# A change to a kernel

A Trainium2 kernel in raw Bass. Each change is traced through the code before it is run; then its result is given, and at the end why.

## The inputs

From the reference program:

~~~python
kernel_name = 'mk_adj_resnorm_d2_adj_768_4b7732'
~~~

The reference program's inputs, by name, type and shape:

~~~text
x: float32 [128, 64, 768]
adj: bool [128, 64, 64]
L0_gnn_W: float32 [12, 768, 64]
L0_gnn_b: float32 [64]
L0_gnn_w_src: float32 [12, 64, 1]
L0_gnn_w_dst: float32 [12, 64, 1]
L0_gnn_H_w: float32 [768, 768]
L0_gnn_H_b: float32 [768]
L1_gnn_Wq: float32 [768, 768]
L1_gnn_bq: float32 [768]
L1_gnn_Wk: float32 [768, 768]
L1_gnn_bk: float32 [768]
L1_gnn_Wv: float32 [768, 768]
L1_gnn_bv: float32 [768]
L1_gnn_Wf: float32 [768, 768]
L1_gnn_bf: float32 [768]
~~~

## The kernel

This version passes the check below. Parts that the changes do not touch are left out, as marked.

~~~python
from contextlib import ExitStack
import concourse.bass as bass
from concourse import mybir
F32 = mybir.dt.float32
F32R = mybir.dt.float32r
U8 = mybir.dt.uint8
U16 = mybir.dt.uint16
I32 = mybir.dt.int32
ALU = mybir.AluOpType
ACT = mybir.ActivationFunctionType
AX_X = mybir.AxisListType.X
P = 128
NODES = 64
D = 768
KC = D // P
HALF = D // 2
HEADS0, E0 = 12, 64
HEADS1, E1 = 6, 128
SCALE1 = float(1.0 / (E1 ** 0.5))
LEAKY = 0.2
MASKED0 = -999.0
MASKED1 = -9000000000000000.0
EPS = 1e-5
RSQRT_SEED = float(0x5F3759DF)
GT = 2
GN = GT * P
def banks(ps):
    return ps[:, :, 0:HALF]
def per_head(sb, heads):
    return sb.rearrange("p (a m) -> p a m", a=heads)
def over(col, heads, n):
    return col.unsqueeze(2).to_broadcast([col.shape[0], heads, n])
def rsqrt_seed(dve, var, v, y, seed, eps, done):
    done(dve.tensor_scalar(v, var, eps, None, ALU.add))
    done(dve.tensor_single_scalar(seed, v.bitcast(I32), 1, ALU.arith_shift_right))
    done(dve.tensor_scalar(y.bitcast(I32), seed, -1.0, RSQRT_SEED, ALU.mult, ALU.add))
def rsqrt_round(dve, v, y, q, r, done):
    done(dve.tensor_tensor(q, y, y, ALU.mult))
    done(dve.tensor_tensor(q, q, v, ALU.mult))
    done(dve.tensor_scalar(r, q, 0.375, -1.25, ALU.mult, ALU.add))
    done(dve.tensor_tensor(r, r, q, ALU.mult))
    done(dve.scalar_tensor_tensor(out=y, in0=r, scalar=1.875, in1=y, op0=ALU.add, op1=ALU.mult))
RSQRT_STEPS = 13
def product(pe, out, left, right):
    terms = [(c, a, b) for c in range(KC) for a, b in ((0, 0), (0, 1), (1, 0))]
    for n, (c, a, b) in enumerate(terms):
        ins = pe.matmul(out, left[a][c], right[b][c], start=(n == 0), stop=(n == len(terms) - 1))
    return ins
def identity(pool, ident, ones, sem_ones, sem_ident):
    pool.wait_ge(sem_ones, 1)
    pool.affine_select(out=ident, in_=ones, compare_op=ALU.is_equal, fill=0.0, base=0,
                       pattern=[[-1, P]], channel_multiplier=1).then_inc(sem_ident, 1)
def two_graph_layers(nc, x, adj, W0, b0, w_src, w_dst, H_t, H_b, Wq, bq, Wk, bk, Wv, bv, Wf, bf, out):
    NT = x.shape[0] // P
    NG = x.shape[0] // GN
    HB = HEADS0 // 2
    EW = E0 + 1
    BLK = 512
    PAIRS = HEADS1 // 2
    PN = 2 * GT
    EARLY = 6
    PREFETCH = 14
    feat_rows = nc.dram_tensor("feat_scratch", list(x.shape), F32).ap()
    gate_rows = nc.dram_tensor("gate_scratch", list(x.shape), F32).ap()
    dst_rows = nc.dram_tensor("dst_scratch", [2, P * HEADS0], F32).ap()
    def tiles(a):
        return a.rearrange("(t p) d -> t p d", p=P)
    def groups(a):
        return a.rearrange("(g t p) d -> g p t d", t=GT, p=P)
    x_t, adj_t, feat_t, gate_t = tiles(x), tiles(adj), tiles(feat_rows), tiles(gate_rows)
    x_g, adj_g, out_g = groups(x), groups(adj), groups(out)
    with ExitStack() as ctx:
        def sem(name):
            return ctx.enter_context(nc.semaphore(name))
        base = -(-nc.sbuf_base // 32) * 32
        def at(offset, name, shape, dt=F32):
            return nc.alloc_sbuf_tensor_at(name, shape, dt, offset=base + offset)
        MAT = KC * D * 4
        wq_hi, wq_lo, wk_hi, wk_lo = (at(n * MAT, name, [P, KC, D], F32R)
                                      for n, name in enumerate(("wq_hi", "wq_lo", "wk_hi", "wk_lo")))
        w0_hi = at(4 * MAT, "w0_hi", [P, KC, 2 * D], F32R)
        w0_lo = at(6 * MAT, "w0_lo", [P, KC, 2 * D], F32R)
        wv_hi, wv_lo, wf_hi, wf_lo = (at((4 + n) * MAT, name, [P, KC, D], F32R)
                                      for n, name in enumerate(("wv_hi", "wv_lo", "wf_hi", "wf_lo")))
        w0_raw = at(6 * MAT, "w0_raw", [P, KC, 2 * D])
        wq_raw, wk_raw, wv_raw, wf_raw = (at(n * MAT, name, [P, KC, D])
# ... lines 87 to 89 left out
        BOTH = 8 * MAT
# ... lines 91 to 96 left out
        S = BOTH + 800 + GT * D * 4
# ... lines 98 to 118 left out
        not_adj = at(S + 55648, "not_adj", [P, 2, NODES], U8)
        dst = at(S + 55776, "dst", [P, HEADS0])
        src = at(S + 55840, "src", [P, 2, HEADS0])
        neg_max = at(S + 55936, "neg_max", [P, HEADS0])
        row_inv = at(S + 56000, "row_inv", [P, 2, HB])
        masked = at(S + 56064, "masked", [P, 1])
        b_less1 = at(S + 56096, "b_less1", [P, E0])
        x1T_hi = at(S, "x1T_hi", [P, KC, GN], F32R)
        x1T_lo = at(S + 6144, "x1T_lo", [P, KC, GN], F32R)
        qT = at(S + 12288, "qT", [P, 2, 2, GN])
        kT = at(S + 16384, "kT", [P, 2, GN])
        mask = at(S + 18432, "mask", [P, GT, NODES])
        adj1_u8 = at(S + 18944, "adj1_u8", [P, 2, GT, NODES], U8)
        scores_sb = at(S + 19200, "scores_sb", [P, PN, NODES])
        bq_col, bk_col, bv_col = (at(S + 20224 + 32 * n, name, [P, HEADS1])
                                  for n, name in enumerate(("bq_col", "bk_col", "bv_col")))
        neg_max1, row_sum1, row_inv1 = (at(S + 20320 + 32 * n, name, [P, PN])
                                        for n, name in enumerate(("neg_max1", "row_sum1", "row_inv1")))
        probs1T = at(S + 20416, "probs1T", [P, 2, PN, P])
        feat_in = at(S + 24512, "feat_in", [P, D])
        gate_in = at(S + 27584, "gate_in", [P, D])
        x_odd = at(S + 30656, "x_odd", [P, GT, D])
        v_tok = at(S + 36800, "v_tok", [P, GT, D])
        cT_hi = at(S + 42944, "cT_hi", [P, KC, GN], F32R)
        cT_lo = at(S + 49088, "cT_lo", [P, KC, GN], F32R)
        bf_all = at(S + 55232, "bf_all", [P, D])
        x1_tok = [x_even, x_odd]
        with ExitStack() as banks0:
            ps_hg = banks0.enter_context(nc.psum_tensor("ps_hg", [P, 3 * BLK], F32))
            ps_t = banks0.enter_context(nc.psum_tensor("ps_t", [P, 2, BLK], F32))
            ps_pv = banks0.enter_context(nc.psum_tensor("ps_pv", [P, 2, BLK], F32))
        ps_k, ps_s, ps_pt, ps_c, ps_a0, ps_a1, ps_a2, ps_q = (
            ctx.enter_context(nc.psum_tensor(name, [P, BLK], F32))
            for name in ("ps_k", "ps_s", "ps_pt", "ps_c", "ps_a0", "ps_a1", "ps_a2", "ps_q"))
        ps_a = [ps_a0, ps_a1, ps_a2]
        ps_x = [ps_q, ps_k, ps_s]
        ps_ctx = [ps_c, ps_c, ps_pt]
        v_order = [0, 2, 1, 3]
        v_bank = [0, 1, 2, 0]
        o_bank = [1, 2, 0, 1]
        memsets, ident_ok, fixed = (sem(n) for n in ("memsets", "ident_ok", "fixed"))
        b_in, Hb_in, wdst_in, wsrc_in = (sem(n) for n in ("b_in", "Hb_in", "wdst_in", "wsrc_in"))
        w0_in = [sem(f"w0_in{n}") for n in range(2 * KC)]
        w0_rounded, w0_ready = sem("w0_rounded"), sem("w0_ready")
        x_in, xT_done, split_done, turned, joined, hi_done, lo_done = (
            sem(n) for n in ("x_in", "xT_done", "split_done", "turned", "joined", "hi_done", "lo_done"))
        adj_in = [sem(f"adj_in{s}") for s in range(4)]
        h_done, g_done, pt_done, pv_done = (sem(n) for n in ("h_done", "g_done", "pt_done", "pv_done"))
        tanh_done, h_copied, mask_done, thdst_done, thsrc_done, dst_done, src_done = (
            sem(n) for n in ("tanh_done", "h_copied", "mask_done", "thdst_done", "thsrc_done", "dst_done", "src_done"))
        dst_stored, dst_in = sem("dst_stored"), sem("dst_in")
        sum_done, leaky_done, masked_done, max_done, shift_done, exp_done, ptc_done = (
            sem(n) for n in ("sum_done", "leaky_done", "masked_done", "max_done", "shift_done", "exp_done", "ptc_done"))
        inv_done, att_done, relu_done, eexp_done, elu_done = (
            sem(n) for n in ("inv_done", "att_done", "relu_done", "eexp_done", "elu_done"))
        z_done, gate_done, feat_stored, gate_stored = (
            sem(n) for n in ("z_done", "gate_done", "feat_stored", "gate_stored"))
        w1_in = [sem(f"w1_in{n}") for n in range(4 * KC)]
        w1_rounded, w1_ready = sem("w1_rounded"), sem("w1_ready")
        cols_in, bf_in, bd_zero = (sem(n) for n in ("cols_in", "bf_in", "bd_zero"))
        x1_in = [sem(f"x1_in{s}") for s in range(2)]
        adj1_in = [sem(f"adj1_in{s}") for s in range(2)]
        stored = [sem(f"stored{s}") for s in range(2)]
        fg_first = [sem(f"fg_first{t}") for t in range(GT)]
        fg_in, delta_done, gated_done, mixed = (sem(n) for n in ("fg_in", "delta_done", "gated_done", "mixed"))
        in_stat, in_mv, in_newton, x1_ready = (sem(n) for n in ("in_stat", "in_mv", "in_newton", "x1_ready"))
        x1T_done, x1hi_done, x1lo_done = (sem(n) for n in ("x1T_done", "x1hi_done", "x1lo_done"))
        v_done, v_copied, o_done, o_added = (sem(n) for n in ("v_done", "v_copied", "o_done", "o_added"))
        q_done, q_copied, k_done, k_copied, s_done = (
            sem(n) for n in ("q_done", "q_copied", "k_done", "k_copied", "s_done"))
        bias_mask, logit_done, max1_done, exp1_done, inv1_done, probs_done = (
            sem(n) for n in ("bias_mask", "logit_done", "max1_done", "exp1_done", "inv1_done", "probs_done"))
        pt1_done, ptc_act, ptc_dve, c_done, c_hi, c_lo = (
            sem(n) for n in ("pt1_done", "ptc_act", "ptc_dve", "c_done", "c_hi", "c_lo"))
        biased, stat_done, mv_done, newton, norm_done = (
            sem(n) for n in ("biased", "stat_done", "mv_done", "newton", "norm_done"))
        block = ctx.enter_context(nc.Block())
        def graph(g):
            return slice(g * NODES, (g + 1) * NODES)
        def copy_block(copy, buf, t, g, signal):
            s = graph(g)
            out_ = probs1T[s, buf, :, s].rearrange("p (h t) n -> p h t n", t=GT)[:, :, t, :]
            src_ = ps_pt[t * NODES:(t + 1) * NODES, 0:2 * P].rearrange("p (h n) -> p h n", h=2)[:, :, s]
            copy(out_, src_).then_inc(signal, 1)
        w0_chunks = [(src_, c, raw[:, c, cols], w0_hi[:, c, cols], w0_lo[:, c, cols])
                     for src_, raw, cols in ((W0, w0_raw, slice(0, D)), (H_t, w0_raw, slice(D, 2 * D))) for c in range(KC)]
        w1_chunks = [(src_, c, raw[:, c, :], hi[:, c, :], lo[:, c, :])
                     for src_, raw, hi, lo in ((Wq, wq_raw, wq_hi, wq_lo), (Wk, wk_raw, wk_hi, wk_lo),
                                               (Wv, wv_raw, wv_hi, wv_lo), (Wf, wf_raw, wf_hi, wf_lo))
                     for c in range(KC)]
        EARLY_W1 = 2 * KC
        def load_chunk(sp, chunk, signal):
            src_, c, raw, _, _ = chunk
            sp.dma_start(raw, src_[c * P:(c + 1) * P, :]).then_inc(signal, 16)
        def w0_round(act, n):
            _, _, raw, hi, _ = w0_chunks[n]
            act.wait_ge(w0_in[n], 16)
            act.copy(hi, raw).then_inc(w0_rounded, 1)
        def w0_rest(dve, n):
            _, _, raw, hi, lo = w0_chunks[n]
            dve.wait_ge(w0_rounded, n + 1)
            dve.tensor_tensor(lo, raw, hi.bitcast(F32), ALU.subtract).then_inc(w0_ready, 1)
        def w1_round(act, n):
            _, _, raw, hi, _ = w1_chunks[n]
            act.wait_ge(w1_in[n], 16)
            act.copy(hi, raw).then_inc(w1_rounded, 1)
        def w1_rest(dve, n):
            _, _, raw, hi, lo = w1_chunks[n]
            dve.wait_ge(w1_rounded, n + 1)
            dve.tensor_tensor(lo, raw, hi.bitcast(F32), ALU.subtract).then_inc(w1_ready, 1)
        @block.sync
        def _(sp):
            def load_x(T):
                sp.dma_start(x_tok[:, :], x_t[T]).then_inc(x_in, 16)
            def load_adj(T):
                sp.dma_start(adj_u8[:, T % 4, :], adj_t[T]).then_inc(adj_in[T % 4], 16)
            def store_gate(T):
                sp.wait_ge(gate_done, 2 * (T + 1))
                sp.dma_start(gate_t[T], gate[:, :]).then_inc(gate_stored, 16)
            def store_feat(T):
                sp.wait_ge(elu_done, T + 1)
                rows = feat_t[T].rearrange("(g n) (half f) -> half n g f", g=2, half=2)
                for half in range(2):
                    sp.dma_start(rows[half], feat[graph(half), :].rearrange("n (g f) -> n g f", g=2)).then_inc(feat_stored, 16)
# ... lines 243 to 251 left out
            def turn_x(T):
                sp.wait_ge(split_done, T - 1)
                if T >= 3:
                    sp.wait_ge(joined, T - 2)
                sp.dma_start_transpose(planesT.rearrange("p h (c n) -> p (h c) n", n=P),
                                       planes.rearrange("p h (c d) -> p (h c) d", d=P)).then_inc(turned, 16)
# ... lines 258 to 271 left out
            for T in range(NT):
# ... lines 273 to 283 left out
                if T == EARLY - 1:
                    sp.dma_start(x1_tok[0][:, :, :], x_g[0]).then_inc(x1_in[0], 16)
                    for t in range(GT):
                        sp.wait_ge(feat_stored, 32 * (t + 1))
# ... lines 288 to 310 left out
            def feat_and_gate(G, t):
                sp.wait_ge(feat_stored, 32 * (GT * G + t + 1))
                sp.wait_ge(gate_stored, 16 * (GT * G + t + 1))
                sp.dma_start(feat_in[:, :], feat_t[GT * G + t]).then_inc(fg_in, 16)
                sp.dma_start(gate_in[:, :], gate_t[GT * G + t]).then_inc(fg_in, 16)
            sp.wait_ge(src_done, NT)
            sp.wait_ge(z_done, NT)
            feat_and_gate(1, 0)
            sp.wait_ge(pt_done, NT)
            sp.dma_start(x1_tok[1][:, :, :], x_g[1]).then_inc(x1_in[1], 16)
            store_feat(NT - 1)
            sp.wait_ge(gate_stored, 16 * NT)
            sp.dma_start(bf_all[:, :], bf.partition_broadcast(P)).then_inc(bf_in, 16)
            sp.wait_ge(mixed, GT + 1)
            feat_and_gate(1, 1)
            for G in range(NG):
                s = G % 2
                if G + 2 < NG:
                    sp.wait_ge(mixed, GT * (G + 2))
                    feat_and_gate(G + 2, 0)
                for t in range(GT):
                    sp.wait_ge(norm_done, GT * G + t + 1)
                    sp.dma_start(out_g[G][:, t, :], x1_tok[s][:, t, :]).then_inc(stored[s], 16)
                if G + 2 < NG:
                    sp.dma_start(adj1_u8[:, s], adj_g[G + 2]).then_inc(adj1_in[s], 16)
                    sp.wait_ge(stored[s], 16 * GT * (G // 2 + 1))
                    sp.dma_start(x1_tok[s][:, :, :], x_g[G + 2]).then_inc(x1_in[s], 16)
                    sp.wait_ge(mixed, GT * (G + 2) + 1)
                    feat_and_gate(G + 2, 1)
            for s in range(2):
                sp.wait_ge(stored[s], 16 * GT * (NG // 2))
        @block.gpsimd
        def _(pool):
            pool.memset(ones[:, :], 1.0).then_inc(memsets, 1)
            identity(pool, ident[:, :], ones[:, :], memsets, ident_ok)
            def split_x(T):
                pool.wait_ge(x_in, 16 * (T + 1))
                if T >= 3:
                    pool.wait_ge(turned, 16 * (T - 2))
                pool.tensor_copy(planes[:, :, :],
                                 x_tok[:, :].bitcast(U16).rearrange("p (d h) -> p h d", h=2)).then_inc(split_done, 1)
            pool.wait_ge(b_in, 16)
            pool.tensor_scalar(b_less1[:, :], b_less1[:, :], -1.0, None, ALU.add).then_inc(memsets, 1)
            def gated(G, t, feat_, gate_):
                pool.wait_ge(x1_in[G % 2], 16 * (G // 2 + 1))
                if G == 0:
                    pool.wait_ge(fg_first[t], 32)
                else:
                    pool.wait_ge(fg_in, 32 * (GT * (G - 1) + t + 1))
                pool.tensor_tensor(feat_, feat_, x1_tok[G % 2][:, t, :], ALU.subtract).then_inc(delta_done, 1)
                pool.wait_ge(delta_done, GT * G + t + 1)
                pool.tensor_tensor(feat_, feat_, gate_, ALU.mult).then_inc(gated_done, 1)
            for T in range(NT):
                if T + 2 < NT:
                    split_x(T + 2)
                if T == 0:
                    pool.wait_ge(wsrc_in, 16)
                pool.wait_ge(thdst_done, T + 1)
                pool.wait_ge(ident_ok, 1)
                if T >= 1:
                    pool.wait_ge(src_done, T)
                pool.tensor_tensor(th_src[:, :], th[:, :], wsrc_all[:, :], ALU.mult).then_inc(thsrc_done, 1)
                if EARLY <= T < EARLY + GT:
                    t = T - EARLY
                    gated(0, t, feat_first[:, t, :], gate_first[:, t, :])
            pool.wait_ge(src_done, NT)
            pool.wait_ge(split_done, NT - 2)
            pool.memset(probs1T[:, :, :, :], 0.0).then_inc(bd_zero, 1)
            for t in range(GT):
                gated(1, t, feat_in[:, :], gate_in[:, :])
            pool.wait_ge(bf_in, 16)
            for G in range(NG):
                s = G % 2
                pool.wait_ge(x1T_done, 3 * (G + 1))
                for t in range(GT):
                    pool.tensor_tensor(x1_tok[s][:, t, :], x1_tok[s][:, t, :], bf_all[:, :], ALU.add).then_inc(biased, 1)
                if 1 <= G < NG - 1:
                    for t in range(GT):
                        gated(G + 1, t, feat_in[:, :], gate_in[:, :])
        @block.scalar
        def _(act):
            def round_x(T):
                if T < 2:
                    act.wait_ge(xT_done, T + 1)
                    act.copy(xT[:, T % 2, 0, :, :].rearrange("p (b c) n -> p b (c n)", b=2),
                             banks(ps_t)).then_inc(hi_done, 1)
                    return
                act.wait_ge(turned, 16 * (T - 1))
                act.wait_ge(g_done, T - 1)
                act.copy(xT_raw[:, T % 2, 1].rearrange("p c n -> p (c n)").bitcast(U16).rearrange("p (d h) -> p h d", h=2),
                         planesT[:, :, :]).then_inc(joined, 1)
                act.wait_ge(joined, T - 1)
                act.copy(xT[:, T % 2, 0, :, :], xT_raw[:, T % 2, 1, :, :]).then_inc(hi_done, 1)
            def copy_probs(T):
                act.wait_ge(pt_done, T + 1)
# ... lines 406 to 413 left out
            def gate_of(T):
                act.wait_ge(z_done, T + 1)
                act.activation(gate[:, :], gate[:, :], ACT.Tanh, scale=0.5).then_inc(gate_done, 1)
                act.wait_ge(gate_done, 2 * T + 1)
                act.activation(gate[:, :], gate[:, :], ACT.Copy, scale=0.5, bias=0.5).then_inc(gate_done, 1)
            def mask_of(T):
                act.wait_ge(adj_in[T % 4], 16 * (T // 4 + 1))
                if T >= 2:
                    act.wait_ge(masked_done, T - 1)
                act.activation(not_adj[:, T % 2, :], adj_u8[:, T % 4, :], ACT.Copy, scale=-1.0, bias=1.0).then_inc(mask_done, 1)
            def tanh_h(T):
                act.wait_ge(h_done, T + 1)
                if T >= 1:
                    act.wait_ge(thdst_done, T)
                    act.wait_ge(thsrc_done, T)
                act.activation(th[:, :], ps_hg[:, 0:D], ACT.Tanh).then_inc(tanh_done, 1)
            def exp_scores(T):
                act.wait_ge(shift_done, T + 1)
                act.activation(probs[:, :], logits[:, :], ACT.Exp).then_inc(exp_done, 1)
            def elu_exp(T):
                act.wait_ge(att_done, T + 1)
                if T >= 1:
                    act.wait_ge(feat_stored, 32 * T)
                act.activation(feat[:, :], att[:, :], ACT.Relu, scale=-1.0, bias=-1.0).then_inc(relu_done, 1)
                act.wait_ge(relu_done, T + 1)
                act.activation(feat[:, :], feat[:, :], ACT.Exp, scale=-1.0).then_inc(eexp_done, 1)
# ... lines 440 to 457 left out
                    exp_scores(T - 1)
                if T >= 2:
                    elu_exp(T - 2)
                if PREFETCH < T <= PREFETCH + EARLY_W1 - 2:
                    w1_round(act, T - PREFETCH - 1)
            for n in range(EARLY_W1 - 2, EARLY_W1):
                w1_round(act, n)
            def round_x1(G):
                for n in range(3):
                    act.wait_ge(x1T_done, 3 * G + n + 1)
                    act.copy(x1T_hi[:, 2 * n:2 * n + 2, :],
                             ps_x[n][:, :].rearrange("p (c n) -> p c n", c=2)).then_inc(x1hi_done, 1)
            def heads_out(dst_, ps, col, j, signal):
                for h in range(2):
                    a = 2 * j + h
                    act.activation(dst_[h], ps[:, h * GN:(h + 1) * GN], ACT.Identity,
                                   bias=col[:, a:a + 1]).then_inc(signal, 1)
            def bias_of_mask(G):
                act.wait_ge(adj1_in[G % 2], 16 * (G // 2 + 1))
                if G >= 1:
                    act.wait_ge(logit_done, PAIRS * G)
                act.activation(mask[:, :, :], adj1_u8[:, G % 2], ACT.Copy, scale=-MASKED1, bias=MASKED1).then_inc(bias_mask, 1)
            def q_out(G, j):
                act.wait_ge(q_done, PAIRS * G + j + 1)
                heads_out([qT[:, j % 2, h, :] for h in range(2)], ps_q, bq_col, j, q_copied)
            def k_out(G, j):
                act.wait_ge(k_done, PAIRS * G + j + 1)
                heads_out([kT[:, h, :] for h in range(2)], ps_k, bk_col, j, k_copied)
            def exps(G, j):
                act.wait_ge(max1_done, PAIRS * G + j + 1)
                for k in range(PN):
                    act.activation(scores_sb[:, k, :], scores_sb[:, k, :], ACT.Exp, bias=neg_max1[:, k:k + 1],
                                   accum_out=row_sum1[:, k:k + 1]).then_inc(exp1_done, 1)
            def value_out(G, k):
                n = v_order[k]
                act.wait_ge(v_done, 2 * GT * G + k + 1)
                act.copy(v_tok[:, n // 2, (n % 2) * HALF:(n % 2 + 1) * HALF],
                         ps_a[v_bank[k]][:, 0:HALF]).then_inc(v_copied, 1)
            def probs_out(G, j):
                act.wait_ge(pt1_done, PAIRS * G + j + 1)
                for g in range(2):
                    copy_block(act.copy, (G + j) % 2, 0, g, ptc_act)
            def context_hi(G, j):
                act.wait_ge(c_done, PAIRS * G + j + 1)
                heads_out([cT_hi[:, 2 * j + h, :] for h in range(2)], ps_ctx[j], bv_col, j, c_hi)
            act.wait_ge(g_done, NT)
# ... lines 504 to 556 left out
        def _(dve):
# ... lines 558 to 566 left out
            def softmax_scores(T):
# ... lines 568 to 583 left out
                dve.tensor_reduce(neg_max[:, :], per_head(logits[:, :], HEADS0), AX_X, ALU.max,
                                  negate=True).then_inc(max_done, 1)
                dve.wait_ge(max_done, T + 1)
                dve.tensor_tensor(per_head(logits[:, :], HEADS0), per_head(logits[:, :], HEADS0),
                                  over(neg_max[:, :], HEADS0, NODES), ALU.add).then_inc(shift_done, 1)
            def dst_scores(T):
                dve.wait_ge(tanh_done, T + 1)
                dve.tensor_tensor(th_dst[:, :], th[:, :], wdst_all[:, :], ALU.mult).then_inc(thdst_done, 1)
                dve.wait_ge(thdst_done, T + 1)
                if T >= 1:
                    dve.wait_ge(dst_stored, 16 * T)
                dve.tensor_reduce(dst[:, :], per_head(th_dst[:, :], HEADS0), AX_X, ALU.add).then_inc(dst_done, 1)
            def attention(T):
                pv = ps_pv[:, :, 0:HB * EW].rearrange("p b (a e) -> p b a e", e=EW)
                dve.wait_ge(pv_done, T + 1)
                dve.reciprocal(row_inv[:, :, :], pv[:, :, :, E0]).then_inc(inv_done, 1)
                dve.wait_ge(inv_done, T + 1)
                dve.tensor_tensor(att[:, :].rearrange("p (b a e) -> p b a e", b=2, e=E0), pv[:, :, :, 0:E0],
                                  row_inv[:, :, :].unsqueeze(3).to_broadcast([P, 2, HB, E0]),
                                  ALU.mult).then_inc(att_done, 1)
            def bias_h(T):
                dve.wait_ge(h_done, T + 1)
                dve.wait_ge(tanh_done, T + 1)
                if T >= 2:
                    dve.wait_ge(pv_done, T - 1)
                dve.tensor_tensor(h_one[:, T % 2, :, 0:E0], per_head(ps_hg[:, 0:D], HEADS0),
                                  b_less1[:, :].unsqueeze(1).to_broadcast([P, HEADS0, E0]),
                                  ALU.add).then_inc(h_copied, 1)
            def src_scores(T):
                dve.wait_ge(thsrc_done, T + 1)
                dve.tensor_reduce(src[:, T % 2, :], per_head(th_src[:, :], HEADS0), AX_X, ALU.add).then_inc(src_done, 1)
            def bias_g(T):
                dve.wait_ge(g_done, T + 1)
                if T >= 1:
                    dve.wait_ge(gate_stored, 16 * T)
                dve.tensor_tensor(gate[:, :], ps_hg[:, D:2 * D], Hb_less1[:, :], ALU.add).then_inc(z_done, 1)
            def elu(T):
                dve.wait_ge(eexp_done, T + 1)
                dve.scalar_tensor_tensor(out=feat[:, :], in0=att[:, :], scalar=-1.0, in1=feat[:, :],
                                         op0=ALU.max, op1=ALU.add).then_inc(elu_done, 1)
            def counted(signal, start):
                n = [start]
                def done(ins):
                    n[0] += 1
                    ins.then_inc(signal, 1)
                    dve.wait_ge(signal, n[0])
                return done
            def rstd_start(signal, count):
                done = counted(signal, count * RSQRT_STEPS)
                rsqrt_seed(dve, mean_var[:, :, 1], var[:, :], rstd[:, :], seed[:, :], EPS, done)
                rsqrt_round(dve, var[:, :], rstd[:, :], sq[:, :], tmp[:, :], done)
            def rstd_end(signal, count):
                rsqrt_round(dve, var[:, :], rstd[:, :], sq[:, :], tmp[:, :], counted(signal, count * RSQRT_STEPS + 8))
# ... lines 637 to 645 left out
            def input_moments(G):
                dve.wait_ge(in_stat, GT * (G + 1))
                for t in range(GT):
                    dve.bn_aggr(mean_var[:, t, :], stats[:, t]).then_inc(in_mv, 1)
                dve.wait_ge(in_mv, GT * (G + 1))
            def input_norm(G):
                for t in range(GT):
                    dve.tensor_scalar(x1_tok[G % 2][:, t, :], x1_tok[G % 2][:, t, :], mean_var[:, t, 0:1],
                                      rstd[:, t:t + 1], ALU.subtract, ALU.mult).then_inc(x1_ready, 1)
            dve.memset(masked[:, :], MASKED0).then_inc(fixed, 1)
            dve.memset(h_one[:, :, :, E0:EW], 1.0).then_inc(fixed, 1)
# ... lines 657 to 689 left out
                    rstd_end(in_newton, 0)
                    input_norm(0)
                if PREFETCH < T <= PREFETCH + EARLY_W1 - 2:
                    w1_rest(dve, T - PREFETCH - 1)
            for n in range(EARLY_W1 - 2, EARLY_W1):
                w1_rest(dve, n)
            def rest_x1(G):
                for n in range(3):
                    dve.wait_ge(x1hi_done, 3 * G + n + 1)
                    dve.tensor_tensor(x1T_lo[:, 2 * n:2 * n + 2, :],
                                      ps_x[n][:, :].rearrange("p (c n) -> p c n", c=2),
                                      x1T_hi[:, 2 * n:2 * n + 2, :].bitcast(F32), ALU.subtract).then_inc(x1lo_done, 1)
            def logits_of(G, j):
                dve.wait_ge(s_done, PAIRS * G + j + 1)
                if j == 0:
                    dve.wait_ge(bias_mask, G + 1)
                else:
                    dve.wait_ge(pt1_done, PAIRS * G + j)
                dve.scalar_tensor_tensor(
                    out=scores_sb.rearrange("p (h t) m -> p h t m", t=GT),
                    in0=ps_s[:, 0:2 * P].rearrange("p (h t m) -> p h t m", h=2, t=GT),
                    scalar=SCALE1, in1=mask[:, :, :].unsqueeze(1).to_broadcast([P, 2, GT, NODES]),
                    op0=ALU.mult, op1=ALU.add).then_inc(logit_done, 1)
                dve.wait_ge(logit_done, PAIRS * G + j + 1)
                dve.tensor_reduce(neg_max1[:, :], scores_sb[:, :, :], AX_X, ALU.max, negate=True).then_inc(max1_done, 1)
            def normalise(G, j):
                dve.wait_ge(exp1_done, PN * (PAIRS * G + j + 1))
                dve.reciprocal(row_inv1[:, :], row_sum1[:, :]).then_inc(inv1_done, 1)
                dve.wait_ge(inv1_done, PAIRS * G + j + 1)
                dve.tensor_tensor(scores_sb[:, :, :], scores_sb[:, :, :], over(row_inv1[:, :], PN, NODES),
                                  ALU.mult).then_inc(probs_done, 1)
            def probs_out(G, j):
                dve.wait_ge(pt1_done, PAIRS * G + j + 1)
                for g in range(2):
                    copy_block(dve.tensor_copy, (G + j) % 2, 1, g, ptc_dve)
            def context_lo(G, j):
                dve.wait_ge(c_hi, 2 * (PAIRS * G + j + 1))
                for h in range(2):
                    a = 2 * j + h
                    dve.scalar_tensor_tensor(out=cT_lo[:, a, :], in0=ps_ctx[j][:, h * GN:(h + 1) * GN],
                                             scalar=bv_col[:, a:a + 1], in1=cT_hi[:, a, :].bitcast(F32),
                                             op0=ALU.add, op1=ALU.subtract).then_inc(c_lo, 1)
            rest_x1(0)
            softmax_scores(NT - 1)
# ... lines 734 to 740 left out
            for G in range(NG):
# ... lines 742 to 752 left out
                if G == 0:
                    mix(1, 0, feat_in[:, :])
                    for n in range(KC, KC + 3):
                        w1_rest(dve, EARLY_W1 + n)
                elif G + 1 < NG:
                    mix(G + 1, 1, feat_in[:, :])
                    input_moments(G + 1)
                probs_out(G, 1)
                logits_of(G, 2)
                if 1 <= G < NG - 1:
                    rstd_start(in_newton, G + 1)
                normalise(G, 2)
                if G == 0:
                    mix(1, 1, feat_in[:, :])
                    input_moments(1)
                    rstd_start(in_newton, 1)
                if G + 1 < NG:
                    rstd_end(in_newton, G + 1)
                    input_norm(G + 1)
                context_lo(G, 0)
                probs_out(G, 2)
                if G == 0:
                    for n in range(KC + 3, 2 * KC):
                        w1_rest(dve, EARLY_W1 + n)
                context_lo(G, 1)
                context_lo(G, 2)
                if G + 1 < NG:
                    rest_x1(G + 1)
                dve.wait_ge(biased, GT * (G + 1))
                for n in range(2 * GT):
                    t, cols = n // 2, slice((n % 2) * HALF, (n % 2 + 1) * HALF)
                    x_ = x1_tok[G % 2][:, t, cols]
                    dve.wait_ge(o_done, 2 * GT * G + n + 1)
                    dve.tensor_tensor(x_, ps_a[o_bank[n]][:, 0:HALF], x_, ALU.add).then_inc(o_added, 1)
                    dve.wait_ge(o_added, 2 * GT * G + n + 1)
                    ins = dve.bn_stats(stats[:, t, n % 2, :], x_)
                ins.then_inc(stat_done, 1)
                dve.wait_ge(stat_done, G + 1)
                for t in range(GT):
                    dve.bn_aggr(mean_var[:, t, :], stats[:, t]).then_inc(mv_done, 1)
                dve.wait_ge(mv_done, GT * (G + 1))
                rstd_start(newton, G)
                rstd_end(newton, G)
                for t in range(GT):
                    dve.tensor_scalar(x1_tok[G % 2][:, t, :], x1_tok[G % 2][:, t, :], mean_var[:, t, 0:1],
                                      rstd[:, t:t + 1], ALU.subtract, ALU.mult).then_inc(norm_done, 1)
        @block.tensor
        def _(pe):
            def transpose_x(T):
                pe.wait_ge(x_in, 16 * (T + 1))
                if T == 1:
                    pe.wait_ge(lo_done, 1)
                for c in range(KC):
                    ins = pe.transpose(banks(ps_t)[:, c // 3, (c % 3) * P:(c % 3 + 1) * P],
                                       x_tok[:, c * P:(c + 1) * P], ident[:, :])
                ins.then_inc(xT_done, 1)
            def project(k, T):
                cols = slice(k * BLK, (k + 1) * BLK)
                left = [[xT[:, T % 2, part, c, :] for c in range(KC)] for part in range(2)]
                right = [[t[:, c, cols] for c in range(KC)] for t in (w0_hi, w0_lo)]
# ... lines 813 to 862 left out
            def transpose_x1(G):
                pe.wait_ge(x1_ready, GT * (G + 1))
                if G == 0:
                    pe.wait_ge(h_copied, NT)
                for n in range(3):
                    if G == 0 and n == 2:
                        pe.wait_ge(z_done, NT)
                    for c in range(2):
                        for t in range(GT):
                            ins = pe.transpose(ps_x[n][:, c * GN + t * P:c * GN + (t + 1) * P],
                                               x1_tok[G % 2][:, t, (2 * n + c) * P:(2 * n + c + 1) * P], ident[:, :])
                    ins.then_inc(x1T_done, 1)
            def nodes(T, t):
                return [[a[:, c, t * P:(t + 1) * P] for c in range(KC)] for a in T]
            def weights(hi, lo, cols):
                return [[w[:, c, cols] for c in range(KC)] for w in (hi, lo)]
            x1T, cT = (x1T_hi, x1T_lo), (cT_hi, cT_lo)
            all_nodes = [[a[:, c, :] for c in range(KC)] for a in x1T]
            def heads(hi, lo, ps, j, signal):
                for h in range(2):
                    a = 2 * j + h
                    ins = product(pe, ps[:, h * GN:(h + 1) * GN], weights(hi, lo, slice(a * E1, (a + 1) * E1)), all_nodes)
                ins.then_inc(signal, 1)
            def query(G, j):
                if j > 0:
                    pe.wait_ge(q_copied, 2 * (PAIRS * G + j))
                heads(wq_hi, wq_lo, ps_q, j, q_done)
            def key(G, j):
                if j > 0:
                    pe.wait_ge(k_copied, 2 * (PAIRS * G + j))
                heads(wk_hi, wk_lo, ps_k, j, k_done)
            def scores(G, j):
                pe.wait_ge(q_copied, 2 * (PAIRS * G + j + 1))
                pe.wait_ge(k_copied, 2 * (PAIRS * G + j + 1))
                for h in range(2):
                    for t in range(GT):
                        for g in range(2):
                            n = slice(t * P + g * NODES, t * P + (g + 1) * NODES)
                            k = h * GT + t
                            ins = pe.matmul(ps_s[g * NODES:(g + 1) * NODES, k * NODES:(k + 1) * NODES],
                                            qT[:, j % 2, h, n], kT[:, h, n], start=True, stop=True)
                ins.then_inc(s_done, 1)
            def transpose_probs1(G, j):
                pe.wait_ge(probs_done, PAIRS * G + j + 1)
                for h in range(2):
                    ins = pe.transpose(ps_pt[:, h * P:(h + 1) * P],
                                       scores_sb[:, h * GT:(h + 1) * GT, :].rearrange("p t m -> p (t m)"), ident[:, :])
                ins.then_inc(pt1_done, 1)
            def value(G, k):
                n = v_order[k]
                if G == 0:
                    pe.wait_ge(w1_ready, 3 * KC)
                if k < 2:
                    if G >= 1:
                        pe.wait_ge(o_added, 2 * GT * G - 1 + k)
                elif k == 3:
                    pe.wait_ge(v_copied, 2 * GT * G + 1)
                product(pe, ps_a[v_bank[k]][:, 0:HALF], nodes(x1T, n // 2),
                        weights(wv_hi, wv_lo, slice((n % 2) * HALF, (n % 2 + 1) * HALF))).then_inc(v_done, 1)
            def context(G, j):
                pe.wait_ge(ptc_act, 2 * (PAIRS * G + j + 1))
                pe.wait_ge(ptc_dve, 2 * (PAIRS * G + j + 1))
                pe.wait_ge(v_copied, 2 * GT * G + (2 if j == 0 else 4))
                if j == 1:
                    pe.wait_ge(c_lo, 2 * (PAIRS * G + 1))
                for h in range(2):
                    for t in range(GT):
                        a = 2 * j + h
                        ins = pe.matmul(ps_ctx[j][:, h * GN + t * P:h * GN + (t + 1) * P],
                                        v_tok[:, t, a * E1:(a + 1) * E1], probs1T[:, (G + j) % 2, h * GT + t, :],
                                        start=True, stop=True)
                ins.then_inc(c_done, 1)
            def output(G, n):
                if G == 0:
                    pe.wait_ge(w1_ready, 4 * KC)
                if n < 3:
                    pe.wait_ge(v_copied, 2 * GT * G + n + 2)
                else:
                    pe.wait_ge(o_added, 2 * GT * G + 1)
                left = nodes(cT, n // 2)
                right = weights(wf_hi, wf_lo, slice((n % 2) * HALF, (n % 2 + 1) * HALF))
                for c in range(KC):
                    if n == 0 and c % 2 == 0:
                        pe.wait_ge(c_lo, 2 * (PAIRS * G + c // 2 + 1))
                    for k, (a, b) in enumerate(((0, 0), (0, 1), (1, 0))):
                        ins = pe.matmul(ps_a[o_bank[n]][:, 0:HALF], left[a][c], right[b][c],
                                        start=(c == 0 and k == 0), stop=(c == KC - 1 and k == 2))
                ins.then_inc(o_done, 1)
            pe.wait_ge(w1_ready, EARLY_W1)
            transpose_x1(0)
            for G in range(NG):
                pe.wait_ge(x1lo_done, 3 * (G + 1))
                query(G, 0)
                if G == 0:
                    values(NT - 2)
                key(G, 0)
# ... lines 959 to 968 left out
                scores(G, 1)
                key(G, 2)
                if G == 0:
                    pe.wait_ge(att_done, NT)
                value(G, 0)
                transpose_probs1(G, 1)
                scores(G, 2)
                value(G, 1)
                value(G, 2)
                context(G, 0)
                transpose_probs1(G, 2)
                value(G, 3)
                if G + 1 < NG:
                    transpose_x1(G + 1)
                context(G, 1)
                context(G, 2)
                for n in range(2 * GT):
                    output(G, n)
def kernel(x, adj, L0_gnn_W, L0_gnn_b, L0_gnn_w_src, L0_gnn_w_dst, L0_gnn_H_w, L0_gnn_H_b, L1_gnn_Wq, L1_gnn_bq,
           L1_gnn_Wk, L1_gnn_bk, L1_gnn_Wv, L1_gnn_bv, L1_gnn_Wf, L1_gnn_bf):
    import numpy as np
    import concourse.bacc as bacc
    from concourse.bass_utils import run_bass_kernel_spmd
    B, N, _ = x.shape
    def head_columns(bias):
        return np.ascontiguousarray(np.asarray(bias).reshape(HEADS1, E1).T)
    arrays = {
        "x": np.asarray(x).reshape(B * N, D),
        "adj": np.asarray(adj).reshape(B * N, N),
        "W0": np.ascontiguousarray(np.asarray(L0_gnn_W).transpose(1, 0, 2)).reshape(D, D),
        "b0": np.asarray(L0_gnn_b),
        "w_src": np.asarray(L0_gnn_w_src).reshape(D),
        "w_dst": np.asarray(L0_gnn_w_dst).reshape(D),
        "H_t": np.ascontiguousarray(np.asarray(L0_gnn_H_w).T),
        "H_b": np.asarray(L0_gnn_H_b),
        "Wq": np.asarray(L1_gnn_Wq), "bq": head_columns(L1_gnn_bq),
        "Wk": np.asarray(L1_gnn_Wk), "bk": head_columns(L1_gnn_bk),
        "Wv": np.asarray(L1_gnn_Wv), "bv": head_columns(L1_gnn_bv),
        "Wf": np.asarray(L1_gnn_Wf), "bf": np.asarray(L1_gnn_bf),
    }
    nc = bacc.Bacc("TRN2", target_bir_lowering=False, num_devices=1)
    args = [nc.dram_tensor(n, a.shape, mybir.dt.from_np(a.dtype), kind="ExternalInput").ap()
            for n, a in arrays.items()]
    args.append(nc.dram_tensor("out", (B * N, D), F32, kind="ExternalOutput").ap())
    two_graph_layers(nc, *args)
    result = run_bass_kernel_spmd(nc, [arrays], core_ids=[0])
    return result.results[0]["out"].reshape(B, N, D)
~~~

## The check

Each version is built for the chip and then run in the instruction-level simulator with its race detector on. The run must end, and the outputs must be finite and agree with the reference within bounds. A version can fail by a data race, a semaphore race, a deadlock, NaN or inf, wrong values, a read of memory that it has not written, or a refusal by the build. The simulator fills memory that was never written with NaN and refuses most reads of bytes that still belong to an earlier tile.

## Change 1, to the kernel above

~~~diff
--- before.py
+++ after.py
@@ -59,6 +59,7 @@
     PAIRS = HEADS1 // 2
     PN = 2 * GT
     EARLY = 6
+    BY_DMA = 2
     PREFETCH = 14
     feat_rows = nc.dram_tensor("feat_scratch", list(x.shape), F32).ap()
     gate_rows = nc.dram_tensor("gate_scratch", list(x.shape), F32).ap()
@@ -125,6 +126,8 @@
         b_less1 = at(S + 56096, "b_less1", [P, E0])
         x1T_hi = at(S, "x1T_hi", [P, KC, GN], F32R)
         x1T_lo = at(S + 6144, "x1T_lo", [P, KC, GN], F32R)
+        x1T_raw = at(S + 6144, "x1T_raw", [P, KC, GN])
+        planes1T = at(S, "planes1T", [P, GT, 2, D], U16)
         qT = at(S + 12288, "qT", [P, 2, 2, GN])
         kT = at(S + 16384, "kT", [P, 2, GN])
         mask = at(S + 18432, "mask", [P, GT, NODES])
@@ -137,6 +140,7 @@
         probs1T = at(S + 20416, "probs1T", [P, 2, PN, P])
         feat_in = at(S + 24512, "feat_in", [P, D])
         gate_in = at(S + 27584, "gate_in", [P, D])
+        planes1 = at(S + 24512, "planes1", [P, GT, 2, D], U16)
         x_odd = at(S + 30656, "x_odd", [P, GT, D])
         v_tok = at(S + 36800, "v_tok", [P, GT, D])
         cT_hi = at(S + 42944, "cT_hi", [P, KC, GN], F32R)
@@ -183,6 +187,7 @@
         fg_in, delta_done, gated_done, mixed = (sem(n) for n in ("fg_in", "delta_done", "gated_done", "mixed"))
         in_stat, in_mv, in_newton, x1_ready = (sem(n) for n in ("in_stat", "in_mv", "in_newton", "x1_ready"))
         x1T_done, x1hi_done, x1lo_done = (sem(n) for n in ("x1T_done", "x1hi_done", "x1lo_done"))
+        split1_done, turned1, joined1 = (sem(n) for n in ("split1_done", "turned1", "joined1"))
         v_done, v_copied, o_done, o_added = (sem(n) for n in ("v_done", "v_copied", "o_done", "o_added"))
         q_done, q_copied, k_done, k_copied, s_done = (
             sem(n) for n in ("q_done", "q_copied", "k_done", "k_copied", "s_done"))
@@ -200,6 +205,8 @@
             out_ = probs1T[s, buf, :, s].rearrange("p (h t) n -> p h t n", t=GT)[:, :, t, :]
             src_ = ps_pt[t * NODES:(t + 1) * NODES, 0:2 * P].rearrange("p (h n) -> p h n", h=2)[:, :, s]
             copy(out_, src_).then_inc(signal, 1)
+        def turn_of(G, t):
+            return GT * (G - BY_DMA) + t + 1
         w0_chunks = [(src_, c, raw[:, c, cols], w0_hi[:, c, cols], w0_lo[:, c, cols])
                      for src_, raw, cols in ((W0, w0_raw, slice(0, D)), (H_t, w0_raw, slice(D, 2 * D))) for c in range(KC)]
         w1_chunks = [(src_, c, raw[:, c, :], hi[:, c, :], lo[:, c, :])
@@ -323,10 +330,20 @@
             sp.dma_start(bf_all[:, :], bf.partition_broadcast(P)).then_inc(bf_in, 16)
             sp.wait_ge(mixed, GT + 1)
             feat_and_gate(1, 1)
+            def turn_x1(G, t):
+                sp.wait_ge(split1_done, turn_of(G, t))
+                sp.wait_ge(v_done, 2 * GT * G)
+                sp.dma_start_transpose(planes1T[:, t].rearrange("p h (c n) -> p (h c) n", n=P),
+                                       planes1[:, t].rearrange("p h (c d) -> p (h c) d", d=P)).then_inc(turned1, 16)
             for G in range(NG):
                 s = G % 2
+                if BY_DMA <= G + 1 < NG:
+                    for t in range(GT):
+                        turn_x1(G + 1, t)
                 if G + 2 < NG:
                     sp.wait_ge(mixed, GT * (G + 2))
+                    if G + 1 >= BY_DMA:
+                        sp.wait_ge(turned1, 16 * turn_of(G + 1, GT - 1))
                     feat_and_gate(G + 2, 0)
                 for t in range(GT):
                     sp.wait_ge(norm_done, GT * G + t + 1)
@@ -379,11 +396,28 @@
             for t in range(GT):
                 gated(1, t, feat_in[:, :], gate_in[:, :])
             pool.wait_ge(bf_in, 16)
+            def split_x1(G, t):
+                pool.wait_ge(x1_ready, GT * G + t + 1)
+                pool.tensor_copy(planes1[:, t], x1_tok[G % 2][:, t, :].bitcast(U16).rearrange("p (d h) -> p h d", h=2)
+                                 ).then_inc(split1_done, 1)
+            def join_x1(G, t):
+                pool.wait_ge(turned1, 16 * turn_of(G, t))
+                raw = x1T_raw[:, :, t * P:(t + 1) * P].bitcast(U16).rearrange("p c (n h) -> p h c n", h=2)
+                for h in range(2):
+                    ins = pool.tensor_copy(raw[:, h], planes1T[:, t, h].rearrange("p (c n) -> p c n", n=P))
+                ins.then_inc(joined1, 1)
             for G in range(NG):
                 s = G % 2
-                pool.wait_ge(x1T_done, 3 * (G + 1))
+                if G < BY_DMA:
+                    pool.wait_ge(x1T_done, 3 * (G + 1))
+                else:
+                    for t in range(GT):
+                        split_x1(G, t)
                 for t in range(GT):
                     pool.tensor_tensor(x1_tok[s][:, t, :], x1_tok[s][:, t, :], bf_all[:, :], ALU.add).then_inc(biased, 1)
+                if G >= BY_DMA:
+                    for t in range(GT):
+                        join_x1(G, t)
                 if 1 <= G < NG - 1:
                     for t in range(GT):
                         gated(G + 1, t, feat_in[:, :], gate_in[:, :])
@@ -464,9 +498,13 @@
                 w1_round(act, n)
             def round_x1(G):
                 for n in range(3):
-                    act.wait_ge(x1T_done, 3 * G + n + 1)
-                    act.copy(x1T_hi[:, 2 * n:2 * n + 2, :],
-                             ps_x[n][:, :].rearrange("p (c n) -> p c n", c=2)).then_inc(x1hi_done, 1)
+                    if G < BY_DMA:
+                        act.wait_ge(x1T_done, 3 * G + n + 1)
+                        src_ = ps_x[n][:, :].rearrange("p (c n) -> p c n", c=2)
+                    else:
+                        act.wait_ge(joined1, turn_of(G, GT - 1))
+                        src_ = x1T_raw[:, 2 * n:2 * n + 2, :]
+                    act.copy(x1T_hi[:, 2 * n:2 * n + 2, :], src_).then_inc(x1hi_done, 1)
             def heads_out(dst_, ps, col, j, signal):
                 for h in range(2):
                     a = 2 * j + h
@@ -696,8 +734,9 @@
             def rest_x1(G):
                 for n in range(3):
                     dve.wait_ge(x1hi_done, 3 * G + n + 1)
-                    dve.tensor_tensor(x1T_lo[:, 2 * n:2 * n + 2, :],
-                                      ps_x[n][:, :].rearrange("p (c n) -> p c n", c=2),
+                    src_ = (ps_x[n][:, :].rearrange("p (c n) -> p c n", c=2) if G < BY_DMA
+                            else x1T_raw[:, 2 * n:2 * n + 2, :])
+                    dve.tensor_tensor(x1T_lo[:, 2 * n:2 * n + 2, :], src_,
                                       x1T_hi[:, 2 * n:2 * n + 2, :].bitcast(F32), ALU.subtract).then_inc(x1lo_done, 1)
             def logits_of(G, j):
                 dve.wait_ge(s_done, PAIRS * G + j + 1)
@@ -776,7 +815,7 @@
                         w1_rest(dve, EARLY_W1 + n)
                 context_lo(G, 1)
                 context_lo(G, 2)
-                if G + 1 < NG:
+                if G + 1 < BY_DMA:
                     rest_x1(G + 1)
                 dve.wait_ge(biased, GT * (G + 1))
                 for n in range(2 * GT):
@@ -786,6 +825,8 @@
                     dve.tensor_tensor(x_, ps_a[o_bank[n]][:, 0:HALF], x_, ALU.add).then_inc(o_added, 1)
                     dve.wait_ge(o_added, 2 * GT * G + n + 1)
                     ins = dve.bn_stats(stats[:, t, n % 2, :], x_)
+                    if n == 1 and BY_DMA <= G + 1 < NG:
+                        rest_x1(G + 1)
                 ins.then_inc(stat_done, 1)
                 dve.wait_ge(stat_done, G + 1)
                 for t in range(GT):
@@ -919,34 +960,56 @@
                     pe.wait_ge(v_copied, 2 * GT * G + 1)
                 product(pe, ps_a[v_bank[k]][:, 0:HALF], nodes(x1T, n // 2),
                         weights(wv_hi, wv_lo, slice((n % 2) * HALF, (n % 2 + 1) * HALF))).then_inc(v_done, 1)
-            def context(G, j):
+            def context_of(G, j, h, t):
+                a = 2 * j + h
+                return pe.matmul(ps_ctx[j][:, h * GN + t * P:h * GN + (t + 1) * P], v_tok[:, t, a * E1:(a + 1) * E1],
+                                 probs1T[:, (G + j) % 2, h * GT + t, :], start=True, stop=True)
+            def probs_copied(G, j):
                 pe.wait_ge(ptc_act, 2 * (PAIRS * G + j + 1))
                 pe.wait_ge(ptc_dve, 2 * (PAIRS * G + j + 1))
-                pe.wait_ge(v_copied, 2 * GT * G + (2 if j == 0 else 4))
-                if j == 1:
-                    pe.wait_ge(c_lo, 2 * (PAIRS * G + 1))
+            def first_context(G):
+                probs_copied(G, 0)
+                pe.wait_ge(v_copied, 2 * GT * G + 2)
                 for h in range(2):
                     for t in range(GT):
-                        a = 2 * j + h
-                        ins = pe.matmul(ps_ctx[j][:, h * GN + t * P:h * GN + (t + 1) * P],
-                                        v_tok[:, t, a * E1:(a + 1) * E1], probs1T[:, (G + j) % 2, h * GT + t, :],
-                                        start=True, stop=True)
+                        ins = context_of(G, 0, h, t)
                 ins.then_inc(c_done, 1)
-            def output(G, n):
-                if G == 0:
-                    pe.wait_ge(w1_ready, 4 * KC)
-                if n < 3:
-                    pe.wait_ge(v_copied, 2 * GT * G + n + 2)
-                else:
-                    pe.wait_ge(o_added, 2 * GT * G + 1)
+            def last_contexts(G):
+                probs_copied(G, 1)
+                pe.wait_ge(c_lo, 2 * (PAIRS * G + 1))
+                pe.wait_ge(v_copied, 2 * GT * G + 3)
+                for h, t in ((0, 0), (0, 1), (1, 0)):
+                    context_of(G, 1, h, t)
+                probs_copied(G, 2)
+                for h in range(2):
+                    context_of(G, 2, h, 0)
+                pe.wait_ge(v_copied, 2 * GT * (G + 1))
+                context_of(G, 1, 1, 1).then_inc(c_done, 1)
+                for h in range(2):
+                    ins = context_of(G, 2, h, 1)
+                ins.then_inc(c_done, 1)
+            def output_chunk(n, c):
                 left = nodes(cT, n // 2)
                 right = weights(wf_hi, wf_lo, slice((n % 2) * HALF, (n % 2 + 1) * HALF))
+                for k, (a, b) in enumerate(((0, 0), (0, 1), (1, 0))):
+                    ins = pe.matmul(ps_a[o_bank[n]][:, 0:HALF], left[a][c], right[b][c],
+                                    start=(c == 0 and k == 0), stop=(c == KC - 1 and k == 2))
+                return ins
+            def first_outputs(G):
+                if G == 0:
+                    pe.wait_ge(w1_ready, 4 * KC)
+                for j in range(PAIRS):
+                    pe.wait_ge(c_lo, 2 * (PAIRS * G + j + 1))
+                    for n in range(2):
+                        for c in (2 * j, 2 * j + 1):
+                            ins = output_chunk(n, c)
+                        if j == PAIRS - 1:
+                            ins.then_inc(o_done, 1)
+            def output(G, n):
+                if n == 3:
+                    pe.wait_ge(o_added, 2 * GT * G + 1)
                 for c in range(KC):
-                    if n == 0 and c % 2 == 0:
-                        pe.wait_ge(c_lo, 2 * (PAIRS * G + c // 2 + 1))
-                    for k, (a, b) in enumerate(((0, 0), (0, 1), (1, 0))):
-                        ins = pe.matmul(ps_a[o_bank[n]][:, 0:HALF], left[a][c], right[b][c],
-                                        start=(c == 0 and k == 0), stop=(c == KC - 1 and k == 2))
+                    ins = output_chunk(n, c)
                 ins.then_inc(o_done, 1)
             pe.wait_ge(w1_ready, EARLY_W1)
             transpose_x1(0)
@@ -975,14 +1038,14 @@
                 scores(G, 2)
                 value(G, 1)
                 value(G, 2)
-                context(G, 0)
+                first_context(G)
                 transpose_probs1(G, 2)
                 value(G, 3)
-                if G + 1 < NG:
+                if G + 1 < BY_DMA:
                     transpose_x1(G + 1)
-                context(G, 1)
-                context(G, 2)
-                for n in range(2 * GT):
+                last_contexts(G)
+                first_outputs(G)
+                for n in range(2, 2 * GT):
                     output(G, n)
 def kernel(x, adj, L0_gnn_W, L0_gnn_b, L0_gnn_w_src, L0_gnn_w_dst, L0_gnn_H_w, L0_gnn_H_b, L1_gnn_Wq, L1_gnn_bq,
            L1_gnn_Wk, L1_gnn_bk, L1_gnn_Wv, L1_gnn_bv, L1_gnn_Wf, L1_gnn_bf):
~~~

### Trace

1. The hunks, in order.
 - Constant `BY_DMA = 2`.
 - `x1T_raw` at S+6144 (over `x1T_lo`) and `planes1T` at S (over `x1T_hi`).
 - `planes1` at S+24512, over `feat_in` and `gate_in`.
 - Semaphores `split1_done`, `turned1`, `joined1`, and helper `turn_of`.
 - SP: `turn_x1`, and a `turned1` wait before `feat_and_gate(G + 2, 0)`.
 - Pool: `split_x1` and `join_x1`; the `x1T_done` wait stays for G < 2 only.
 - ACT `round_x1` and DVE `rest_x1` read `x1T_raw` for G >= 2; `rest_x1` moves into the output loop at n == 1.
 - PE: contexts split into `first_context` and `last_contexts`; outputs 0 and 1 interleaved over ps_a1 and ps_a2; `transpose_x1` stops after group 1.

2. Overlays. `planes1` takes 2*2*768*2 = 6144 bytes per partition, S+24512 to S+30656, exactly up to `x_odd`. `planes1T` takes 6144 bytes, S to S+6144. `x1T_raw` takes 6*256*4 = 6144 bytes, ending at `qT`. No new neighbour is touched. The semaphores grow by three and a count of the printed ones gives under 150, below the 256 on the core, of which some are reserved.

3. Is `planes1` written while `feat_in` or `gate_in` is still live? `split_x1(2, 0)` waits `x1_ready` >= 5, raised by `input_norm(2)`, which DVE issues after `mix(2, 1)` and `input_moments(2)`. The body of `mix` is left out, but the moments it feeds are waited on through `in_stat`. `gate_in` was last read by Pool's own `gated(2, 1)`, earlier in its queue and on the same partitions. The next load, `feat_and_gate(3, 0)`, waits `turned1` >= 16*turn_of(2, 1) = 32, the total for the two turns of group 2. That full count cannot be reached early, so this overwrite is safe.

4. Is `planes1T` written while PE still reads `x1T_hi`? `turn_x1(2, t)` has `sp.wait_ge(v_done, 2 * GT * G)` = 8, all values of groups 0 and 1. Queries and keys come earlier on PE, and matmuls complete in program order. The same chain protects `x1T_lo` from `join_x1`, which waits for the turn. Closed by that `v_done` line.

5. Transpose operands. `planes1[:, t]` is [128, 2, 768] in uint16, viewed as [p, 12, 128], as the earlier `turn_x` has it. The dtype is 2-byte, the engine SP is HWDGE, the destination is SBUF, and offsets are multiples of 32. Both transposes are issued from SP, so they form one stream in the Trainium skill's sense, and the corruption rule for two streams does not apply.

6. Counts on `turned1`. For group 2, `turn_of` gives 1 and 2. SP issues, in `for t in range(GT): turn_x1(G + 1, t)`, the t = 0 turn after `split1_done` >= 1 and the t = 1 turn after `split1_done` >= 2. Both turns repeat the same `v_done` wait, already met for t = 1. Nothing in `turn_x1` waits for `turned1`.
 Pool issues the two splits back to back, and the bias adds after them, before any join. So SP can issue both turns with no completion between them, and both do `.then_inc(turned1, 16)`.
 Pool's `join_x1(2, 0)` then waits `turned1` >= 16*1 = 16. Can the second turn's increments count towards this 16? Page "DMA: Bandwidth & Descriptors" of the Trainium skill says up to 16 engines finish independently, each adding one, and that two DMAs in flight on one semaphore can satisfy the earlier threshold with the later one's increments. It also says completion is not FIFO per issuing engine. For instance, 12 engines done with turn 0 and 4 of them done with turn 1 give 16 while 4 engines of turn 0 are outstanding. Nothing after the issue closes this.

7. Does it recur? For group 3 the thresholds are 48 and 64, again with both turns in flight; for every later group likewise. The wait for t = 1 is a total, hence safe; the wait for t = 0 is the ambiguous one. The consequence would be `planes1T[:, 0]` read before it is fully written.
 The rest of the code avoids this shape: `w0_in` and `adj_in` have a semaphore per transfer in flight, `fg_first` and `fg_in` are waited on at 32 for a pair, and `turn_x` waits `joined` so that one turn precedes another.

8. Join and rounding. `join_x1` increments `joined1` only on its second copy; each Pool core is in order, so its completion covers the first. `round_x1` waits `joined1` >= turn_of(G, 1) before overwriting `planes1T` with `x1T_hi`. `rest_x1` waits `x1hi_done`, then subtracts in place at equal addresses. These orderings hold apart from step 6.

9. Bias. For G >= 2 Pool adds `bf_all` to `x1_tok` after both splits, which read the same partitions earlier in the queue. PE no longer reads `x1_tok` there, so the dropped `x1T_done` wait loses nothing.

10. Contexts. `v_order` = [0, 2, 1, 3], so `v_copied` 4G+3 covers token tile 0 fully and the first half of tile 1. Heads 2 (both t), 3 at t = 0, and 4 and 5 at t = 0 need just that; the rest follow `v_copied` 4(G+1). ps_c is rewritten after `c_lo` of pair 0, and ps_pt after `probs_copied(G, 2)`. `c_done` rises for pair 1, then pair 2, in the order its waiters count.

11. Outputs. Outputs 0 and 1 go to ps_a1 and ps_a2, separate banks, so the interleaved accumulation groups do not clear each other. The removed `v_copied` waits are covered by 4(G+1) in `last_contexts`. Output 3 still waits `o_added` 4G+1 for ps_a1.

12. Could the moved `rest_x1(G + 1)` deadlock? At G = 1 it needs ACT's `round_x1(2)`, hence Pool's joins, SP's turns, `v_done` 8 and `x1_ready` 6. `value(1, 3)` and `input_norm(2)` come before that point on PE and DVE. SP reaches the turns after iteration 0, whose `norm_done` waits concern group 0. The ACT main loop is left out, so its exact place for `round_x1` is not judged. The printed chain has no cycle.

13. Weighing. Overlays, banks, counts of PE waits and the queue order hold. The fault is `pool.wait_ge(turned1, 16 * turn_of(G, t))` at t = 0, with two unordered DMA transposes raising `turned1`. It is there at group 2 on the first use. The stale read of `planes1T` follows from it, but the wait itself comes first. The forecast is a semaphore race.

Verdict before the run: it fails with a semaphore race (chance of passing: 7 in 100).

### Result

The version failed with a data race.

~~~text
RaceCondition: Single-core race (core 0)
WRITE(x_even_74) without proper synchronization with prior op READ(x_even_74) which is Pool instruction #152, but this WRITE is only synchronized with Pool instructions through #151.
Prior Instruction I-2500 :  PL TensorCopy wait:S[x1_ready]>=5 out=[dt.uint16@planes1_119_set:[[3072, 128], [1, 1536]]] in=[dt.uint16@x_even_74_set:[[3072, 128], [1, 2], [2, 768]]]  update:S[split1_done]++1
Current Instruction I-2503 :  PL TensorTensor out=[dt.float32@x_even_74_set:[[1536, 128], [1, 768]]] in=[dt.float32@x_even_74_set:[[1536, 128], [1, 768]], dt.float32@bf_all_124_set:[[768, 128], [1, 768]]] op=AluOpType.add  update:S[biased]++1
~~~

## Trying a fix

I-2500 is `split_x1(2, 0)`: it waits `x1_ready` >= 5 and, as Pool instruction #152, reads `x_even`. I-2503 is the bias add, which writes `x_even` in place but is ordered only through Pool #151. The change dropped the `x1T_done` wait for G >= 2 and put only splits before the adds. Step 9 trusted queue order, but a Pool instruction does not wait for its predecessor to complete. Each add needs its own split's completion, so it should wait `split1_done` >= `turn_of(G, t)`; the total for both splits would also do but asks for more. Another missing order stands in `join_x1`: at t = 0 it waits `turned1` >= 16 with both turns in flight. Waiting for the group's total, 32 in group 2, cures that without serialising the turns.

~~~diff
--- before.py
+++ after.py
@@ -402,5 +402,5 @@
                                  ).then_inc(split1_done, 1)
             def join_x1(G, t):
-                pool.wait_ge(turned1, 16 * turn_of(G, t))
+                pool.wait_ge(turned1, 16 * turn_of(G, GT - 1))
                 raw = x1T_raw[:, :, t * P:(t + 1) * P].bitcast(U16).rearrange("p c (n h) -> p h c n", h=2)
                 for h in range(2):
@@ -415,4 +415,6 @@
                         split_x1(G, t)
                 for t in range(GT):
+                    if G >= BY_DMA:
+                        pool.wait_ge(split1_done, turn_of(G, t))
                     pool.tensor_tensor(x1_tok[s][:, t, :], x1_tok[s][:, t, :], bf_all[:, :], ALU.add).then_inc(biased, 1)
                 if G >= BY_DMA:
~~~

The thresholds 1 and 2 in group 2 match the two splits, both issued before the adds, so no deadlock arises. Both joins now wait for 32. Group 3's turns follow SP's own wait for 32, so their increments come after the counted ones. No storage is added. What remains is the unprinted place of `round_x1` on ACT, and the interleaved 16-bit writes of `join_x1`, which touch disjoint bytes. A pass is likely. Chance of passing: 82 in 100.

The patched version passed the check.

The run confirms that the wait on `split1_done` before each add cures the reported race; the patched version was not run on a chip. The `turned1` hunk changes a threshold in which the second turn's increments could stand in for the first's, but no run tested either hunk alone. It gives up an overlap: the join for t = 0 can no longer start while the turn for t = 1 is unfinished. The DMA transposes and the rest of the change stay.

## Why change 1 failed

The rule that decides the case comes from the message: an earlier Pool instruction in the queue does not count as finished for a later overlapping write without proper synchronization, such as a semaphore wait or an explicit drain. Before the change no `split_x1` existed. The readers just before the add were PE transposes, and `pool.wait_ge(x1T_done, 3 * (G + 1))` ordered the add after them.

On a chip harm from this race is unlikely (not run). Both instructions start at partition 0, so core k reads and later writes the same 16 partitions, and the GPSIMD page of the Trainium skill has a core start its next instruction after finishing its share of the last; the hazard between two cores does not arise.

The trace in hindsight. Step 9 went wrong: it closed the add with "both splits, which read the same partitions earlier in the queue". It took queue order for completion and counted only PE's reads when judging the dropped `x1T_done` wait, though `split_x1` was a new reader. The printed code gave a hint: `gated` places `pool.wait_ge(delta_done, GT * G + t + 1)` between two Pool instructions on the same partitions, whereas the split and the add had no wait on `split1_done` between them.

Step 3 leaned on the same queue argument for `gate_in`, which is not a sufficient reason there either. Step 13 carried the error into its summary, which says that "the queue order hold", and so the forecast named `turned1` instead of the add.

Steps 6 and 7 named another fault, and their reasoning holds: the second turn's increments are ordered neither after Pool's wait for 16 nor after the increments which that wait counted. The first run did not report it, and whether the checker would have is not run. The patched version waits for the group's total, which needs both turns in full, and SP itself waits for that total before it issues the next group's turns.

To carry over. When a change adds a Pool read of a buffer that a later Pool instruction overwrites, look for semaphore waits that order the write after the read, directly or through another engine; a dropped wait on another engine's reads must be rechecked against the new reader as well.
